# A change to a kernel

A Trainium2 kernel in raw Bass. Each change is traced through the code before it is run; then its result is given, and at the end why.

## The inputs

From the reference program:

~~~python
kernel_name = 'mk_cond_resid_d1_seqx_r4_55f2ae'
~~~

The reference program's inputs, by name, type and shape:

~~~text
x: float32 [128, 64, 256]
cond_256: float32 [128, 64]
L0_cond_Wq: float32 [256, 256]
L0_cond_Wk: float32 [256, 256]
L0_cond_Wv: float32 [256, 256]
L0_cond_Wo: float32 [256, 256]
L0_cond_g1w: float32 [256, 64]
L0_cond_g1b: float32 [256]
L0_cond_b1w: float32 [256, 64]
L0_cond_b1b: float32 [256]
L0_cond_g2w: float32 [256, 64]
L0_cond_g2b: float32 [256]
L0_cond_b2w: float32 [256, 64]
L0_cond_b2b: float32 [256]
L0_cond_gate_w: float32 [1024, 256]
L0_cond_hid_w: float32 [1024, 256]
L0_cond_out_w: float32 [256, 1024]
~~~

## The kernel

This version passes the check below. Parts that the changes do not touch are left out, as marked.

~~~python
from contextlib import ExitStack
import concourse.bass as bass
from concourse import mybir
ALU = mybir.AluOpType
ACT = mybir.ActivationFunctionType
AX_X = mybir.AxisListType.X
F32 = mybir.dt.float32
F32R = mybir.dt.float32r
P = 128
B, L, D = 128, 64, 256
DT = 64
HEADS, DH = 16, 16
HID = 4 * D
EPS = 1e-6
SEQS = 8
TOK = SEQS * L
TILES = B // SEQS
BLK = TOK // P
CH = D // P
PAIRS = HEADS // 2
ROWS = 2 * DH
CHUNKS = HID // P
TOGETHER = P // ROWS
ROUNDS = PAIRS // TOGETHER
KEPT = 4
FILL_K, FILL_STEP = 8, 4
GATE, HIDDEN, Y, PAIR = 0, 1, 2, 4
def conditioned_block(nc, x, xT, condT, modT, attW, gateT, hidT, outT, consts, out):
    x_t = x.rearrange("(t k s) l c -> t (s l) k c", k=BLK, s=P // L)
    out_t = out.rearrange("(t k s) l c -> t (s l) k c", k=BLK, s=P // L)
    with ExitStack() as ctx:
        def sb(name, shape, dt=F32):
            return ctx.enter_context(nc.sbuf_tensor(name, shape, dt))
        def sem(name):
            return ctx.enter_context(nc.semaphore(name))
        ps = ctx.enter_context(nc.psum_tensor("ps", [P, 8, 512], F32))
# ... lines 37 to 47 left out
        hid_w_lo = sb("hid_w_lo", [P, CH, HID], F32R)
        out_w_hi = sb("out_w_hi", [P, CHUNKS, D], F32R)
        out_w_lo = sb("out_w_lo", [P, CHUNKS, D], F32R)
        cond_sb = sb("cond_sb", [DT, B])
        result = sb("result", [P, BLK, D])
        mod_w = result[0:DT, :, :]
        mod = sb("mod", [P, 4, CH, B])
        eps = sb("eps", [P, BLK])
        minus_half = sb("minus_half", [P, BLK])
        x_in = sb("x_in", [P, BLK, D])
        ms1 = sb("ms1", [P, BLK])
        mse1 = sb("mse1", [P, BLK])
        inv1 = sb("inv1", [P, BLK])
        squares = sb("squares", [P, BLK, D])
        xT_in = sb("xT_in", [P, CH, TOK])
        inv1_rows = nc.dram_tensor("inv1_rows", (BLK, P), F32, kind="Internal").ap()
        inv1_all = sb("inv1_all", [P, TOK])
        xn1 = sb("xn1", [P, CH, TOK])
        xn1_hi = sb("xn1_hi", [P, CH, TOK], F32R)
        xn1_lo = sb("xn1_lo", [P, CH, TOK], F32R)
        queries = sb("queries", [P, CH, TOK])
        keys = sb("keys", [P, CH, SEQS, 2, L])
        values = sb("values", [P, SEQS, PAIRS, ROWS])
        row_max = sb("row_max", [P, TOGETHER, SEQS])
        probs = sb("probs", [P, TOGETHER, TOK])
        sums = sb("sums", [P, TOGETHER, SEQS])
        recip = sb("recip", [P, TOGETHER, SEQS])
        probsT = sb("probsT", [P, TOGETHER, TOK])
        attT_hi = sb("attT_hi", [P, 2, TOK], F32R)
        attT_lo = sb("attT_lo", [P, 2, TOK], F32R)
        x_res = sb("x_res", [P, BLK, D])
        x_plus_x1 = sb("x_plus_x1", [P, BLK, D])
        x1 = shared[:, 2, :].rearrange("p (k n) -> p k n", k=BLK)
        ms2 = sb("ms2", [P, BLK])
        mse2 = sb("mse2", [P, BLK])
        inv2 = sb("inv2", [P, BLK])
        x_scaled2 = shared[:, 0, :].rearrange("p (k n) -> p k n", k=BLK)
        xn2 = shared[:, 1, :].rearrange("p (c n) -> p c n", c=CH)
        xn2_hi = sb("xn2_hi", [P, CH, TOK], F32R)
        xn2_lo = sb("xn2_lo", [P, CH, TOK], F32R)
        act_g = shared[:, 3, 0:TOK]
        h = sb("h", [P, 2, TOK])
        h_hi = sb("h_hi", [P, KEPT, TOK], F32R)
        h_lo = sb("h_lo", [P, KEPT, TOK], F32R)
        consts_in, mod_in, att_w_in, gate_w_in, hid_w_in, out_w_in = map(
            sem, ["consts_in", "mod_in", "att_w_in", "gate_w_in", "hid_w_in", "out_w_in"])
        w_hi_done, w_split = sem("w_hi_done"), sem("w_split")
        mod_mm, mod_done, table_loaded, powers_set = map(sem, ["mod_mm", "mod_done", "table_loaded", "powers_set"])
        x_loaded, xT_loaded, x_res_done, stored = sem("x_loaded"), sem("xT_loaded"), sem("x_res_done"), sem("stored")
        inv1_out, inv1_in, inv1_mm = sem("inv1_out"), sem("inv1_in"), sem("inv1_mm")
        ms1_done, mse1_done, inv1_done, scaled1 = map(sem, ["ms1_done", "mse1_done", "inv1_done", "scaled1"])
        gained1, xn1_first, xn1_second, xn1_hi_done, xn1_lo_done = map(
            sem, ["gained1", "xn1_first", "xn1_second", "xn1_hi_done", "xn1_lo_done"])
        q_mm, q_act_done, q_dve_done, k_mm, k_act_done, k_dve_done, v_mm, v_act_done, v_dve_done = map(
            sem, ["q_mm", "q_act_done", "q_dve_done", "k_mm", "k_act_done", "k_dve_done", "v_mm", "v_act_done",
                  "v_dve_done"])
        score_mm, max_done, shift_done, exp_done, summed, recip_done, divided, probsT_mm, probsT_done = map(
            sem, ["score_mm", "max_done", "shift_done", "exp_done", "summed", "recip_done", "divided", "probsT_mm",
                  "probsT_done"])
        pv_mm, zeros_set = sem("pv_mm"), sem("zeros_set")
        attT_hi_done, attT_lo_done, proj_mm, x1_done, sum_done = map(
            sem, ["attT_hi_done", "attT_lo_done", "proj_mm", "x1_done", "sum_done"])
        ms2_done, mse2_done, inv2_done, scaled2, scaled2_rest = map(
            sem, ["ms2_done", "mse2_done", "inv2_done", "scaled2", "scaled2_rest"])
        xT2_done, gained2, xn2_first, xn2_second, xn2_hi_done, xn2_lo_first, xn2_lo_second = map(
            sem, ["xT2_done", "gained2", "xn2_first", "xn2_second", "xn2_hi_done", "xn2_lo_first", "xn2_lo_second"])
        gate_mm, hid_mm, tanh_done, silu_done, h_done, h_hi_done, h_lo_done, down_mm, result_done = map(
            sem, ["gate_mm", "hid_mm", "tanh_done", "silu_done", "h_done", "h_hi_done", "h_lo_done",
                  "down_mm", "result_done"])
        def wait(eng, semaphore, count):
            if not isinstance(count, int) or count > 0:
                eng.wait_ge(semaphore, count)
        def over_tiles(eng, iteration):
            iteration(0, attend=True, mlp=False, finish=False, ahead=True)
            iteration(1, attend=True, mlp=True, finish=False, ahead=True)
            with eng.Fori(2, TILES - 1) as t:
                iteration(t, attend=True, mlp=True, finish=True, ahead=True)
            iteration(TILES - 1, attend=True, mlp=True, finish=True, ahead=False)
            iteration(TILES, attend=False, mlp=True, finish=True, ahead=False)
            iteration(TILES + 1, attend=False, mlp=False, finish=True, ahead=False)
        def alone(t):
            return isinstance(t, int) and t == 0
        def bank_of(t, p):
            return GATE + p % TOGETHER if alone(t) and p >= TOGETHER else PAIR + p % TOGETHER
        def q_bank(u, c):
            return HIDDEN if alone(u) else PAIR + 3 * c
        def k_bank(u, c):
            return (GATE, Y)[c] if alone(u) else PAIR + 1 - c
        def v_bank(u, half):
            return Y + half if alone(u) else PAIR + half
        def att_bank(t, r):
            return PAIR + 2 if r else PAIR if alone(t) else HIDDEN
        def values_of(u, seq, head):
            return ps[seq * L:(seq + 1) * L, v_bank(u, 0):v_bank(u, 0) + 2, :].rearrange(
                "p a (k n h d) -> p (a k) n h d", k=2, h=2, d=DH)[:, :, :, head, :]
        def value_rows(seq, head):
            return values[head * L:(head + 1) * L, :, :, :].rearrange(
                "p (k s) n c -> p k s n c", s=2)[:, :, seq, :, head * DH:(head + 1) * DH]
        block = ctx.enter_context(nc.Block())
        @block.sync
        def _(sp):
            sp.dma_start(x_in[:, :, :], x_t[0]).then_inc(x_loaded, 16)
            sp.dma_start(xT_in[:, :, :], xT[0]).then_inc(xT_loaded, 16)
            sp.dma_start(mod_w, modT).then_inc(mod_in, 16)
            sp.dma_start(raw[:, 0, :], attW).then_inc(att_w_in, 16)
            sp.dma_start(raw[:, 1, :].rearrange("p (c n) -> p c n", c=CH),
                         gateT.rearrange("(c p) n -> p c n", p=P)).then_inc(gate_w_in, 16)
            sp.wait_ge(w_split, 2)
            sp.dma_start(raw[:, 0, :].rearrange("p (c n) -> p c n", c=CH),
                         hidT.rearrange("(c p) n -> p c n", p=P)).then_inc(hid_w_in, 16)
            sp.wait_ge(w_split, 3)
            sp.dma_start(raw[:, 1, :].rearrange("p (j n) -> p j n", j=CHUNKS),
                         outT.rearrange("(j p) n -> p j n", p=P)).then_inc(out_w_in, 16)
            def iteration(t, attend, mlp, finish, ahead):
                if ahead:
                    sp.wait_ge(scaled1, t + 1)
                    sp.dma_start(xT_in[:, :, :], xT[t + 1]).then_inc(xT_loaded, 16)
                if finish and (attend or mlp):
                    sp.wait_ge(result_done, 2 * (t - 1))
                    sp.dma_start(out_t[t - 2], result[:, :, :]).then_inc(stored, 16)
                if finish and not (attend or mlp):
                    for half in range(2):
                        blocks = slice(2 * half, 2 * half + 2)
                        sp.wait_ge(result_done, 2 * (t - 1) - 1 + half)
                        sp.dma_start(out_t[t - 2, :, blocks, :], result[:, blocks, :]).then_inc(stored, 16)
                if ahead:
                    sp.wait_ge(x_res_done, t + 1)
                    sp.wait_ge(ms1_done, t + 1)
                    sp.dma_start(x_in[:, :, :], x_t[t + 1]).then_inc(x_loaded, 16)
                    sp.wait_ge(inv1_done, t + 2)
                    sp.dma_start(inv1_rows.rearrange("k p -> p k"), inv1[:, :],
                                 allow_slow_non_contiguous=True).then_inc(inv1_out, 16)
                    sp.wait_ge(inv1_out, 16 * t + 16)
                    sp.dma_start(inv1_all[:, :], inv1_rows.rearrange("k p -> (k p)").unsqueeze(0).to_broadcast([P, TOK])
                                 ).then_inc(inv1_in, 16)
            over_tiles(sp, iteration)
            sp.wait_ge(stored, 16 * (TILES + 1))
        @block.gpsimd
        def _(pool):
            pool.memset(eps[:, :], EPS).then_inc(powers_set, 1)
            pool.memset(minus_half[:, :], -0.5).then_inc(powers_set, 1)
            pool.memset(values[:, :, :, :], 0.0).then_inc(zeros_set, 1)
            pool.wait_ge(powers_set, 2)
            def inverse_rms(u, ms, ms_done, mse, mse_done, inv, inv_done, read, count):
                pool.wait_ge(ms_done, u + 1)
                nc.gpsimd.tensor_tensor(mse[:, :], ms[:, :], eps[:, :], ALU.add).then_inc(mse_done, 1)
                pool.wait_ge(mse_done, u + 1)
                wait(pool, read, count)
                nc.gpsimd.tensor_tensor(inv[:, :], mse[:, :], minus_half[:, :], ALU.pow).then_inc(inv_done, 1)
            def low_norm1(u, c):
                pool.wait_ge(xn1_hi_done, CH * u + c + 1)
                wait(pool, v_mm, 2 * u)
                nc.gpsimd.tensor_tensor(xn1_lo[:, c, :], xn1[:, c, :], xn1_hi[:, c, :].bitcast(F32),
                                        ALU.subtract).then_inc(xn1_lo_done, 1)
            def low_norm2(u):
                pool.wait_ge(xn2_hi_done, CH * u + 1)
                wait(pool, hid_mm, CHUNKS * u)
                nc.gpsimd.tensor_tensor(xn2_lo[:, 0, :], xn2[:, 0, :], xn2_hi[:, 0, :].bitcast(F32),
                                        ALU.subtract).then_inc(xn2_lo_first, 1)
            def low_hidden(u, j):
                pool.wait_ge(h_hi_done, CHUNKS * u + j + 1)
                wait(pool, down_mm, CHUNKS * u + j - KEPT + 1)
                nc.gpsimd.tensor_tensor(h_lo[:, j % KEPT, :], h[:, j % 2, :], h_hi[:, j % KEPT, :].bitcast(F32),
                                        ALU.subtract).then_inc(h_lo_done, 1)
            def divide(t, p):
                pool.wait_ge(recip_done, PAIRS * t + p + 1)
                own = probs[:, p % TOGETHER, :].rearrange("p (b k) -> p b k", k=L)
                nc.gpsimd.tensor_tensor(own, own, recip[:, p % TOGETHER, :].unsqueeze(2).to_broadcast([P, SEQS, L]),
                                        ALU.mult).then_inc(divided, 1)
            inverse_rms(0, ms1, ms1_done, mse1, mse1_done, inv1, inv1_done, scaled1, 0)
            def low_weights(n, lo, hi, piece):
                pool.wait_ge(w_hi_done, n + 2)
                nc.gpsimd.tensor_tensor(lo, raw[:, piece, :], hi.bitcast(F32), ALU.subtract).then_inc(w_split, 1)
            pool.wait_ge(scaled1, 1)
            for part in range(2):
                pool.wait_ge(w_hi_done, part + 1)
                nc.gpsimd.tensor_tensor(att_w_lo[:, 2 * part:2 * part + 2, :, :].rearrange("p m c n -> p (m c n)"),
                                        raw[:, 0, part * HID:(part + 1) * HID],
                                        att_w_hi[:, 2 * part:2 * part + 2, :, :].rearrange(
                                            "p m c n -> p (m c n)").bitcast(F32), ALU.subtract).then_inc(w_split, 1)
            low_weights(1, gate_w_lo[:, :, :].rearrange("p c n -> p (c n)"),
                        gate_w_hi[:, :, :].rearrange("p c n -> p (c n)"), 1)
            def low_hid_weights():
                low_weights(2, hid_w_lo[:, :, :].rearrange("p c n -> p (c n)"),
                            hid_w_hi[:, :, :].rearrange("p c n -> p (c n)"), 0)
            def low_out_weights():
                low_weights(3, out_w_lo[:, :, :].rearrange("p j n -> p (j n)"),
                            out_w_hi[:, :, :].rearrange("p j n -> p (j n)"), 1)
            def next_inverse(t):
                inverse_rms(t + 1, ms1, ms1_done, mse1, mse1_done, inv1, inv1_done, inv1_out, 16 * t)
            def inverse2(t):
                wait(pool, scaled2_rest, t)
                inverse_rms(t, ms2, ms2_done, mse2, mse2_done, inv2, inv2_done, scaled2, t)
            def sum_of_inputs(u):
                pool.wait_ge(x1_done, 2 * u + 2)
                wait(pool, result_done, 2 * u)
                nc.gpsimd.tensor_tensor(x_plus_x1[:, :, :], x1[:, :, :], x_res[:, :, :], ALU.add).then_inc(sum_done, 1)
            def first_tile(t, ahead):
                u = t - 1
# ... lines 247 to 306 left out
            def after_last(t, finish):
                u = t - 1
                low_hidden(u, 0)
                low_hidden(u, 1)
                low_hidden(u, 2)
                sum_of_inputs(u)
                low_hidden(u, 3)
                low_hidden(u, 4)
                low_hidden(u, 5)
                low_hidden(u, 6)
                low_hidden(u, 7)
            def iteration(t, attend, mlp, finish, ahead):
                if not mlp and attend:
                    first_tile(t, ahead)
                elif not attend and mlp:
                    after_last(t, finish)
                elif not attend:
                    pass
                elif ahead:
                    steady_tile(t, finish, ahead)
                else:
                    last_tile(t, finish, ahead)
            over_tiles(pool, iteration)
        @block.scalar
        def _(act):
            act.dma_start(cond_sb[:, :], condT).then_inc(mod_in, 16)
            act.dma_start(consts_sb[:, :], consts).then_inc(consts_in, 16)
            act.wait_ge(powers_set, 2)
            nc.scalar.activation(ms1[:, :], minus_half[:, :], ACT.Square).then_inc(table_loaded, 1)
            act.wait_ge(table_loaded, 1)
            def high_weights(n, landed, count, hi, piece):
                act.wait_ge(landed, count)
                nc.scalar.copy(hi, raw[:, piece, :]).then_inc(w_hi_done, 1)
            def mean_squares(u, src, ready, counts, trash, read, ms, ms_done):
                wait(act, read[0], read[1])
                for k in range(BLK):
                    if k % 2 == 0:
                        act.wait_ge(ready, counts[k // 2])
                    last = nc.scalar.activation(trash[:, k, :], src[:, k, :], ACT.Square, scale=float(D) ** -0.5,
                                                accum_out=ms[:, k:k + 1])
                last.then_inc(ms_done, 1)
            def second_norm(u, m, src, ready, xn, done):
                act.wait_ge(ready[0], ready[1])
                for b in range(SEQS):
                    tok = slice(b * L, (b + 1) * L)
                    last = nc.scalar.activation(xn[:, 1, tok], src[:, tok], ACT.Identity,
                                                bias=mod[:, m + 1, 1, bass.ds(u * SEQS + b, 1)],
                                                scale=mod[:, m, 1, bass.ds(u * SEQS + b, 1)])
                last.then_inc(done, 1)
            def second_norm1(u):
                second_norm(u, 0, xn1[:, 1, :], (scaled1, u + 1), xn1, xn1_second)
            def second_norm2(u):
                wait(act, xn2_lo_second, u)
                second_norm(u, 2, ps[:, HIDDEN, :], (xT2_done, CH * u + CH), xn2, xn2_second)
            def squares1(u):
                mean_squares(u, x_in, x_loaded, (16 * u + 16, 16 * u + 16), squares, (inv1_done, u), ms1, ms1_done)
            def squares2(u):
                mean_squares(u, x1, x1_done, (2 * u + 1, 2 * u + 2), x_scaled2, (xT2_done, CH * u), ms2, ms2_done)
            def high_norm1(u, c):
                act.wait_ge((xn1_first, xn1_second)[c], u + 1)
                wait(act, v_mm, 2 * u)
                nc.scalar.copy(xn1_hi[:, c, :], xn1[:, c, :]).then_inc(xn1_hi_done, 1)
            def high_norm2(u, c):
                act.wait_ge((xn2_first, xn2_second)[c], u + 1)
                wait(act, hid_mm, CHUNKS * u)
                nc.scalar.copy(xn2_hi[:, c, :], xn2[:, c, :]).then_inc(xn2_hi_done, 1)
            def first_keys(u):
                act.wait_ge(k_mm, CH * u + 1)
                for head in range(2):
                    last = nc.scalar.activation(keys[:, 0, :, head, :],
                                                ps[:, k_bank(u, 0), :].rearrange("p (b q) -> p b q", q=L), ACT.Copy,
                                                scale=head_mask[:, head:head + 1])
                last.then_inc(k_act_done, 1)
            def first_queries(u):
                act.wait_ge(q_mm, CH * u + 1)
                nc.scalar.copy(queries[:, 0, :], ps[:, q_bank(u, 0), :]).then_inc(q_act_done, 1)
            def first_values(u):
                act.wait_ge(v_mm, 2 * u + 2)
                wait(act, pv_mm, ROUNDS * u)
                if alone(u):
                    act.wait_ge(zeros_set, 1)
                for head in range(2):
                    last = nc.scalar.copy(value_rows(0, head), values_of(u, 0, head))
                last.then_inc(v_act_done, 1)
            def tanh(u, j):
                act.wait_ge(gate_mm, CHUNKS * u + j + 1)
                wait(act, h_done, CHUNKS * u + j)
                nc.scalar.activation(act_g[:, :], ps[:, GATE, :], ACT.Tanh, scale=0.5).then_inc(tanh_done, 1)
            def high_hidden(u, j):
                act.wait_ge(h_done, CHUNKS * u + j + 1)
                wait(act, down_mm, CHUNKS * u + j - KEPT + 1)
                nc.scalar.copy(h_hi[:, j % KEPT, :], h[:, j % 2, :]).then_inc(h_hi_done, 1)
            def exp(t, p):
                act.wait_ge(shift_done, PAIRS * t + p + 1)
                own = probs[:, p % TOGETHER, :]
                nc.scalar.activation(own, own, ACT.Exp).then_inc(exp_done, 1)
            def keep_transposed(t, p):
                act.wait_ge(probsT_mm, PAIRS * t + p + 1)
                wait(act, pv_mm, ROUNDS * t + p // TOGETHER)
                nc.scalar.copy(probsT[:, p % TOGETHER, :], ps[:, bank_of(t, p), :]).then_inc(probsT_done, 1)
            def high_attention(t, r):
                act.wait_ge(pv_mm, ROUNDS * t + r + 1)
                wait(act, proj_mm, 2 * t)
                nc.scalar.copy(attT_hi[:, r, :], ps[:, att_bank(t, r), :]).then_inc(attT_hi_done, 1)
# ... lines 411 to 415 left out
            act.wait_ge(consts_in, 16)
            act.wait_ge(mod_done, 2 * CH)
            second_norm1(0)
            for c in range(CH):
# ... lines 420 to 423 left out
            def high_hid_weights():
                high_weights(2, hid_w_in, 16, hid_w_hi[:, :, :].rearrange("p c n -> p (c n)"), 0)
            def high_out_weights():
                high_weights(3, out_w_in, 16, out_w_hi[:, :, :].rearrange("p j n -> p (j n)"), 1)
            def scale_second(t):
                act.wait_ge(inv2_done, t + 1)
                act.wait_ge(ms2_done, t + 1)
                for k in range(BLK // 2):
                    last = nc.scalar.activation(x_scaled2[:, k, :], x1[:, k, :], ACT.Copy, scale=inv2[:, k:k + 1])
                last.then_inc(scaled2, 1)
            def keep_input(t):
                wait(act, sum_done, t)
                act.wait_ge(x_loaded, 16 * t + 16)
                nc.scalar.copy(x_res[:, :, :], x_in[:, :, :]).then_inc(x_res_done, 1)
# ... lines 438 to 582 left out
            def iteration(t, attend, mlp, finish, ahead):
                if not mlp and attend:
                    first_tile(t, ahead)
                elif not attend and mlp:
                    after_last(t, finish)
                elif not attend:
                    pass
                elif ahead:
                    steady_tile(t, finish, ahead)
                else:
                    last_tile(t, finish, ahead)
            over_tiles(act, iteration)
        @block.vector
        def _(dve):
            def scale_rows(u):
                dve.wait_ge(xT_loaded, 16 * u + 16)
                if alone(u):
                    dve.wait_ge(inv1_mm, 1)
                    factors = ps[:, PAIR, :]
                else:
                    dve.wait_ge(inv1_in, 16 * u)
                    factors = inv1_all[:, :]
                wait(dve, xn1_lo_done, CH * u)
                nc.vector.tensor_tensor(xn1[:, :, :], xT_in[:, :, :], factors.unsqueeze(1).to_broadcast([P, CH, TOK]),
                                        ALU.mult).then_inc(scaled1, 1)
            def scale_second_rest(t):
                dve.wait_ge(inv2_done, t + 1)
                for k in range(BLK // 2, BLK):
                    last = nc.vector.tensor_scalar(x_scaled2[:, k, :], x1[:, k, :], inv2[:, k:k + 1], None, ALU.mult)
                last.then_inc(scaled2_rest, 1)
            def of_sequences(m, c, u):
                return mod[:, m, c, bass.ds(u * SEQS, SEQS)].unsqueeze(2).to_broadcast([P, SEQS, L])
            def gain(u, m, src, ready, xn, gained):
                dve.wait_ge(ready[0], ready[1])
                nc.vector.tensor_tensor(xn[:, 0, :].rearrange("p (b q) -> p b q", q=L),
                                        src.rearrange("p (b q) -> p b q", q=L),
                                        of_sequences(m, 0, u), ALU.mult).then_inc(gained, 1)
            def add_shift(u, m, xn, gained, done):
                dve.wait_ge(gained, u + 1)
                dst = xn[:, 0, :].rearrange("p (b q) -> p b q", q=L)
                nc.vector.tensor_tensor(dst, dst, of_sequences(m, 0, u), ALU.add).then_inc(done, 1)
            def first_norm1(u):
                gain(u, 0, xn1[:, 0, :], (scaled1, u + 1), xn1, gained1)
                add_shift(u, 1, xn1, gained1, xn1_first)
            def first_norm2(u):
                wait(dve, xn2_lo_first, u)
                gain(u, 2, ps[:, GATE, :], (xT2_done, CH * u + 1), xn2, gained2)
                add_shift(u, 3, xn2, gained2, xn2_first)
            def low_norm2(u):
                dve.wait_ge(xn2_hi_done, CH * u + 2)
                wait(dve, hid_mm, CHUNKS * u)
                nc.vector.tensor_tensor(xn2_lo[:, 1, :], xn2[:, 1, :], xn2_hi[:, 1, :].bitcast(F32),
                                        ALU.subtract).then_inc(xn2_lo_second, 1)
            def second_keys(u):
                dve.wait_ge(k_mm, CH * u + 2)
                for head in range(2):
                    last = nc.vector.tensor_scalar(
                        keys[:, 1, :, head, :], ps[:, k_bank(u, 1), :].rearrange("p (b q) -> p b q", q=L),
                        head_mask[:, head:head + 1], None, ALU.mult)
                last.then_inc(k_dve_done, 1)
            def second_queries(u):
                dve.wait_ge(q_mm, CH * u + 2)
                nc.vector.tensor_copy(queries[:, 1, :], ps[:, q_bank(u, 1), :]).then_inc(q_dve_done, 1)
            def second_values(u):
                dve.wait_ge(v_mm, 2 * u + 2)
                wait(dve, pv_mm, ROUNDS * u)
                if alone(u):
                    dve.wait_ge(zeros_set, 1)
                for head in range(2):
                    last = nc.vector.tensor_copy(value_rows(1, head), values_of(u, 1, head))
                last.then_inc(v_dve_done, 1)
            def row_maxima(t, p):
                dve.wait_ge(score_mm, ROUNDS * t + p // TOGETHER + 1)
                nc.vector.tensor_reduce(row_max[:, p % TOGETHER, :],
                                        ps[:, bank_of(t, p), :].rearrange("p (b k) -> p b k", k=L),
                                        AX_X, ALU.max).then_inc(max_done, 1)
            def shift(t, p):
                dve.wait_ge(max_done, PAIRS * t + p + 1)
                wait(dve, probsT_mm, PAIRS * t + p - TOGETHER + 1)
                nc.vector.tensor_tensor(probs[:, p % TOGETHER, :].rearrange("p (b k) -> p b k", k=L),
                                        ps[:, bank_of(t, p), :].rearrange("p (b k) -> p b k", k=L),
                                        row_max[:, p % TOGETHER, :].unsqueeze(2).to_broadcast([P, SEQS, L]),
                                        ALU.subtract).then_inc(shift_done, 1)
            def reciprocals(t, p):
                dve.wait_ge(exp_done, PAIRS * t + p + 1)
                nc.vector.tensor_reduce(sums[:, p % TOGETHER, :],
                                        probs[:, p % TOGETHER, :].rearrange("p (b k) -> p b k", k=L),
                                        AX_X, ALU.add).then_inc(summed, 1)
                dve.wait_ge(summed, PAIRS * t + p + 1)
                wait(dve, divided, PAIRS * t + p - TOGETHER + 1)
                nc.vector.reciprocal(recip[:, p % TOGETHER, :], sums[:, p % TOGETHER, :]).then_inc(recip_done, 1)
            def low_attention(t, r):
                dve.wait_ge(attT_hi_done, ROUNDS * t + r + 1)
                wait(dve, proj_mm, 2 * t)
                nc.vector.tensor_tensor(attT_lo[:, r, :], ps[:, att_bank(t, r), :], attT_hi[:, r, :].bitcast(F32),
                                        ALU.subtract).then_inc(attT_lo_done, 1)
            def silu(u, j):
                dve.wait_ge(tanh_done, CHUNKS * u + j + 1)
                nc.vector.scalar_tensor_tensor(act_g[:, :], act_g[:, :], 1.0, ps[:, GATE, :],
                                               ALU.add, ALU.mult).then_inc(silu_done, 1)
            def hidden(u, j):
                dve.wait_ge(silu_done, CHUNKS * u + j + 1)
                dve.wait_ge(hid_mm, CHUNKS * u + j + 1)
                wait(dve, h_lo_done, CHUNKS * u + j - 1)
                nc.vector.scalar_tensor_tensor(h[:, j % 2, :], act_g[:, :], 0.5, ps[:, HIDDEN, :],
                                               ALU.mult, ALU.mult).then_inc(h_done, 1)
            def results(u):
                if isinstance(u, int) and u < 0:
                    return
                dve.wait_ge(down_mm, CHUNKS * (u + 1))
                dve.wait_ge(sum_done, u + 1)
                wait(dve, stored, 16 * u)
                for half in range(2):
                    nc.vector.tensor_tensor(result[:, 2 * half:2 * half + 2, :],
                                            ps[:, Y + half, :].rearrange("p (k n) -> p k n", k=2),
                                            x_plus_x1[:, 2 * half:2 * half + 2, :], ALU.add).then_inc(result_done, 1)
            def add_biases(norm):
                dve.wait_ge(consts_in, 16)
                dve.wait_ge(mod_mm, 2 * CH * (norm + 1))
                for m in (2 * norm, 2 * norm + 1):
                    for c in range(CH):
                        at = ((m % 2) * CH + c) * B
                        nc.vector.tensor_scalar(mod[:, m, c, :], ps[:, Y + norm, at:at + B],
                                                mod_bias[:, m * CH + c:m * CH + c + 1], None,
                                                ALU.add).then_inc(mod_done, 1)
                dve.wait_ge(mod_done, 2 * CH * (norm + 1))
            scale_rows(0)
            add_biases(0)
# ... lines 711 to 716 left out
            def maxima_and_shift(t, p):
                row_maxima(t, p)
                shift(t, p)
            def act_and_gate(u, j):
                silu(u, j)
                hidden(u, j)
            def first_residual(t):
                wait(dve, sum_done, t)
                wait(dve, ms2_done, t)
                if isinstance(t, int) and t == 0:
                    dve.wait_ge(w_split, 5)
                dve.wait_ge(x_res_done, t + 1)
                for half in range(2):
                    dve.wait_ge(proj_mm, 2 * t + half + 1)
                    nc.vector.tensor_tensor(x1[:, 2 * half:2 * half + 2, :],
                                            ps[:, PAIR + 2 + half, :].rearrange("p (k n) -> p k n", k=2),
                                            x_res[:, 2 * half:2 * half + 2, :], ALU.add).then_inc(x1_done, 1)
# ... lines 734 to 772 left out
            def steady_tile(t, finish, ahead):
# ... lines 774 to 797 left out
                hidden(u, 4)
                row_maxima(t, 4)
                row_maxima(t, 5)
                shift(t, 4)
                row_maxima(t, 6)
                shift(t, 5)
                reciprocals(t, 4)
                row_maxima(t, 7)
                shift(t, 6)
                low_attention(t, 0)
                reciprocals(t, 5)
                scale_rows(t + 1)
                reciprocals(t, 6)
                first_norm1(t + 1)
                silu(u, 5)
                shift(t, 7)
                hidden(u, 5)
                reciprocals(t, 7)
                silu(u, 6)
                low_attention(t, 1)
                second_queries(t + 1)
# ... lines 819 to 895 left out
            def iteration(t, attend, mlp, finish, ahead):
                if not mlp and attend:
                    first_tile(t, ahead)
                elif not attend and mlp:
                    after_last(t, finish)
                elif not attend:
                    results(t - 2)
                elif ahead:
                    steady_tile(t, finish, ahead)
                else:
                    last_tile(t, finish, ahead)
            over_tiles(dve, iteration)
        @block.tensor
        def _(pe):
            def three_passes(dst, a_hi, a_lo, b_hi, b_lo, first, last, skip=False):
                nc.tensor.matmul(dst, a_hi, b_hi, start=first, stop=False, skip_group_check=skip)
                nc.tensor.matmul(dst, a_hi, b_lo, start=False, stop=False, skip_group_check=skip)
                return nc.tensor.matmul(dst, a_lo, b_hi, start=False, stop=last, skip_group_check=skip)
            def spread_factors():
                pe.wait_ge(inv1_done, 1)
                for k in range(BLK):
                    last = nc.tensor.transpose(ps[:, PAIR, k * P:(k + 1) * P],
                                               inv1[:, k:k + 1].to_broadcast([P, P]), ident)
                last.then_inc(inv1_mm, 1)
            def transpose_norm2(u, c):
                pe.wait_ge(scaled2, u + 1)
                pe.wait_ge(scaled2_rest, u + 1)
                pe.wait_ge(x1_done, 2 * u + 2)
                wait(pe, h_done, CHUNKS * u)
                if alone(u):
                    pe.wait_ge(probsT_done, TOGETHER + 2)
                for k in range(BLK):
                    last = nc.tensor.transpose(ps[:, GATE + c, k * P:(k + 1) * P],
                                               x_scaled2[:, k, c * P:(c + 1) * P], ident)
                last.then_inc(xT2_done, 1)
            def channel_major(m, c, dst):
                w = slice(c * P, (c + 1) * P)
                for i in range(CH):
                    nc.tensor.matmul(dst, att_w_hi[:, m, i, w], xn1_hi[:, i, :], start=i == 0, stop=False)
                    nc.tensor.matmul(dst, att_w_lo[:, m, i, w], xn1_hi[:, i, :], start=False, stop=False)
                for i in range(CH):
                    last = nc.tensor.matmul(dst, att_w_hi[:, m, i, w], xn1_lo[:, i, :], start=False, stop=i == CH - 1)
                return last
            def keep_clock_up(products, bank=Y + 1):
                for n in range(products):
                    nc.tensor.matmul(ps[:, bank, :], att_w_hi[:, 0, 0, 0:P],
                                     att_w_hi[:, 1, :, :].rearrange("p c n -> p (c n)"), start=True, stop=True)
            def project_q(u, c):
                if alone(u):
                    pe.wait_ge(xn1_lo_done, CH)
                    wait(pe, q_act_done, c)
                else:
                    pe.wait_ge(xn1_lo_done, CH * u + CH)
                    pe.wait_ge(probsT_done, PAIRS * (u - 1) + (TOGETHER + 1, PAIRS)[c])
                    if isinstance(u, int) and u == 1:
                        pe.wait_ge(attT_lo_done, 1)
                channel_major(0, c, ps[:, q_bank(u, c), :]).then_inc(q_mm, 1)
            def project_k(u, c):
                if alone(u):
                    pe.wait_ge(xn1_lo_done, CH)
                elif c == 0:
                    pe.wait_ge(xn1_lo_done, CH * u + CH)
                    pe.wait_ge(probsT_done, PAIRS * (u - 1) + TOGETHER + 2)
                else:
                    pe.wait_ge(q_act_done, u + 1)
                channel_major(1, c, ps[:, k_bank(u, c), :]).then_inc(k_mm, 1)
            def project_v(u, half):
                if not alone(u):
                    pe.wait_ge((k_dve_done, k_act_done)[half], u + 1)
                else:
                    pe.wait_ge(w_split, 2)
                    pe.wait_ge(mod_done, 4 * CH)
                    if half == 0:
                        pe.wait_ge(k_dve_done, 1)
# ... lines 970 to 976 left out
            def scores(t, r):
                if alone(t):
                    pe.wait_ge((k_act_done, k_dve_done)[r], 1)
                    pe.wait_ge((q_act_done, q_dve_done)[r], 1)
                    if r == 1:
                        pe.wait_ge(v_act_done, 1)
                        pe.wait_ge(v_dve_done, 1)
                elif r == 0:
                    pe.wait_ge(k_act_done, t + 1)
                    pe.wait_ge(k_dve_done, t + 1)
                    pe.wait_ge(q_act_done, t + 1)
                    pe.wait_ge(q_dve_done, t + 1)
                    pe.wait_ge(v_act_done, t + 1)
                    pe.wait_ge(v_dve_done, t + 1)
                    pe.wait_ge(x1_done, 2 * t)
                else:
                    pe.wait_ge(probsT_done, PAIRS * t + TOGETHER)
                for b in range(SEQS):
                    k, seq = divmod(b, 2)
                    for g in range(TOGETHER):
                        rows = slice(g * ROWS, g * ROWS + ROWS)
                        last = nc.tensor.matmul(ps[seq * L:(seq + 1) * L, bank_of(t, TOGETHER * r + g),
                                                   k * P:(k + 1) * P],
                                                queries[rows, r, b * L:(b + 1) * L],
                                                keys[rows, r, b, :, :].rearrange("p h q -> p (h q)"),
                                                start=True, stop=True)
                last.then_inc(score_mm, 1)
            def transpose_probs(t, p):
                pe.wait_ge(divided, PAIRS * t + p + 1)
                for k in range(BLK):
                    last = nc.tensor.transpose(ps[:, bank_of(t, p), k * P:(k + 1) * P],
                                               probs[:, p % TOGETHER, k * P:(k + 1) * P], ident)
                last.then_inc(probsT_mm, 1)
            def values_probs(t, r):
                pe.wait_ge(probsT_done, PAIRS * t + TOGETHER * (r + 1))
                if r == 0:
                    if alone(t):
                        pe.wait_ge(v_act_done, 1)
                        pe.wait_ge(v_dve_done, 1)
                    else:
                        pe.wait_ge(h_done, CHUNKS * (t - 1) + 5)
                for b in range(SEQS):
                    tok = slice(b * L, (b + 1) * L)
                    for g in range(TOGETHER):
                        last = nc.tensor.matmul(ps[g * ROWS:(g + 1) * ROWS, att_bank(t, r), tok],
                                                values[:, b, TOGETHER * r + g, :], probsT[:, g, tok],
                                                start=True, stop=True)
                last.then_inc(pv_mm, 1)
            def gate(u, j):
                wait(pe, silu_done, CHUNKS * u + j)
                if j == 0:
                    if alone(u):
                        pe.wait_ge(w_split, 5)
                    pe.wait_ge(xn2_hi_done, CH * u + CH)
                w = slice(j * P, (j + 1) * P)
                for i in range(CH):
                    nc.tensor.matmul(ps[:, GATE, :], gate_w_hi[:, i, w], xn2_hi[:, i, :], start=i == 0, stop=False)
                    nc.tensor.matmul(ps[:, GATE, :], gate_w_lo[:, i, w], xn2_hi[:, i, :], start=False, stop=False)
                if j == 0:
                    pe.wait_ge(xn2_lo_first, u + 1)
                    pe.wait_ge(xn2_lo_second, u + 1)
                for i in range(CH):
                    last = nc.tensor.matmul(ps[:, GATE, :], gate_w_hi[:, i, w], xn2_lo[:, i, :], start=False,
                                            stop=i == CH - 1)
                last.then_inc(gate_mm, 1)
            def hid(u, j, attend=True):
                wait(pe, h_done, CHUNKS * u + j)
                if j == 5 and attend:
                    pe.wait_ge(attT_lo_done, ROUNDS * (u + 1) + 1)
                w = slice(j * P, (j + 1) * P)
                for i in range(CH):
                    nc.tensor.matmul(ps[:, HIDDEN, :], hid_w_hi[:, i, w], xn2_hi[:, i, :], start=i == 0, stop=False)
                    nc.tensor.matmul(ps[:, HIDDEN, :], hid_w_lo[:, i, w], xn2_hi[:, i, :], start=False, stop=False)
                for i in range(CH):
                    last = nc.tensor.matmul(ps[:, HIDDEN, :], hid_w_hi[:, i, w], xn2_lo[:, i, :], start=False,
                                            stop=i == CH - 1)
                last.then_inc(hid_mm, 1)
            def down(u, j):
                pe.wait_ge(h_lo_done, CHUNKS * u + j + 1)
                if j == 0:
                    wait(pe, result_done, 2 * u)
                for k in range(BLK):
                    tok = slice(k * P, (k + 1) * P)
                    last = three_passes(ps[:, Y + k // 2, (k % 2) * D:(k % 2) * D + D],
                                        h_hi[:, j % KEPT, tok], h_lo[:, j % KEPT, tok],
                                        out_w_hi[:, j, :], out_w_lo[:, j, :],
                                        j == 0 and k % 2 == 0, j == CHUNKS - 1, skip=True)
                last.then_inc(down_mm, 1)
            def gains_and_shifts(norm):
                for m in (2 * norm, 2 * norm + 1):
                    for c in range(CH):
                        at = ((m % 2) * CH + c) * B
                        nc.tensor.matmul(ps[:, Y + norm, at:at + B], mod_w[:, m, c * P:(c + 1) * P], cond_sb[:, :],
                                         start=True, stop=True).then_inc(mod_mm, 1)
            pe.wait_ge(mod_in, 2 * 16)
            gains_and_shifts(0)
            pe.wait_ge(consts_in, 16)
            spread_factors()
            gains_and_shifts(1)
            pe.wait_ge(w_hi_done, 1)
            keep_clock_up(FILL_K, HIDDEN)
            pe.wait_ge(w_split, 1)
            project_k(0, 0)
            project_q(0, 0)
            def project_out(t, ahead):
                pe.wait_ge(attT_lo_done, ROUNDS * t + ROUNDS)
                if ahead:
                    pe.wait_ge(q_dve_done, t + 2)
                for k in range(BLK):
                    tok = slice(k * P, (k + 1) * P)
                    for c in range(CH):
                        last = three_passes(ps[:, PAIR + 2 + k // 2, (k % 2) * D:(k % 2) * D + D],
                                            attT_hi[:, c, tok], attT_lo[:, c, tok],
                                            att_w_hi[:, 3, c, :], att_w_lo[:, 3, c, :], c == 0, c == CH - 1)
                    if k % 2:
                        last.then_inc(proj_mm, 1)
            def first_tile(t, ahead):
                u = t - 1
                project_k(0, 1)
                scores(t, 0)
                project_v(0, 1)
                project_v(0, 0)
                transpose_probs(t, 0)
                project_q(0, 1)
                transpose_probs(t, 1)
                scores(t, 1)
                transpose_probs(t, 2)
                transpose_probs(t, 3)
                values_probs(t, 0)
                transpose_probs(t, 4)
                transpose_probs(t, 5)
                transpose_probs(t, 6)
                transpose_probs(t, 7)
                values_probs(t, 1)
                project_q(t + 1, 0)
                project_q(t + 1, 1)
                project_k(t + 1, 0)
                project_out(t, ahead)
                project_k(t + 1, 1)
# ... lines 1116 to 1119 left out
            def steady_tile(t, finish, ahead):
# ... lines 1121 to 1128 left out
                hid(u, 2)
                transpose_probs(t, 0)
                transpose_probs(t, 1)
                gate(u, 3)
                hid(u, 3)
                transpose_probs(t, 2)
                transpose_probs(t, 3)
                gate(u, 4)
                hid(u, 4)
                scores(t, 1)
                values_probs(t, 0)
                gate(u, 5)
                down(u, 1)
                down(u, 2)
                down(u, 3)
                down(u, 4)
                hid(u, 5)
                transpose_probs(t, 4)
                transpose_probs(t, 5)
# ... lines 1148 to 1152 left out
                project_k(t + 1, 0)
                values_probs(t, 1)
                project_q(t + 1, 1)
                gate(u, 7)
# ... lines 1157 to 1166 left out
            def last_tile(t, finish, ahead):
# ... lines 1168 to 1176 left out
                transpose_probs(t, 1)
                gate(u, 3)
                hid(u, 3)
                transpose_probs(t, 2)
                transpose_probs(t, 3)
                gate(u, 4)
                scores(t, 1)
                hid(u, 4)
                gate(u, 5)
                values_probs(t, 0)
                down(u, 0)
                down(u, 1)
                transpose_probs(t, 4)
                transpose_probs(t, 5)
                hid(u, 5)
                gate(u, 6)
                transpose_probs(t, 6)
                transpose_probs(t, 7)
                hid(u, 6)
                values_probs(t, 1)
                gate(u, 7)
                project_out(t, ahead)
# ... lines 1199 to 1233 left out
            def iteration(t, attend, mlp, finish, ahead):
                if not mlp and attend:
                    first_tile(t, ahead)
                elif not attend and mlp:
                    after_last(t, finish)
                elif not attend:
                    pass
                elif ahead:
                    steady_tile(t, finish, ahead)
                else:
                    last_tile(t, finish, ahead)
            over_tiles(pe, iteration)
_NAMES = ["x", "xT", "condT", "modT", "attT", "gateT", "hidT", "outT", "consts"]
def kernel(**inputs):
# ... lines 1248 to 1264 left out
    for name in _NAMES:
        v = np.ascontiguousarray(laid[name])
        arrays[f"in_{name}"] = v
        args.append(nc.dram_tensor(f"in_{name}", v.shape, mybir.dt.from_np(v.dtype), kind="ExternalInput").ap())
    args.append(nc.dram_tensor("out_0", (B, L, D), F32, kind="ExternalOutput").ap())
# ... lines 1270 to 1273 left out
~~~

## The check

Each version is built for the chip and then run in the instruction-level simulator with its race detector on. The run must end, and the outputs must be finite and agree with the reference within bounds. A version can fail by a data race, a semaphore race, a deadlock, NaN or inf, wrong values, a read of memory that it has not written, or a refusal by the build. The simulator fills memory that was never written with NaN and refuses most reads of bytes that still belong to an earlier tile.

## Change 1, to the kernel above

~~~diff
--- before.py
+++ after.py
@@ -60,8 +60,6 @@
         inv1 = sb("inv1", [P, BLK])
         squares = sb("squares", [P, BLK, D])
         xT_in = sb("xT_in", [P, CH, TOK])
-        inv1_rows = nc.dram_tensor("inv1_rows", (BLK, P), F32, kind="Internal").ap()
-        inv1_all = sb("inv1_all", [P, TOK])
         xn1 = sb("xn1", [P, CH, TOK])
         xn1_hi = sb("xn1_hi", [P, CH, TOK], F32R)
         xn1_lo = sb("xn1_lo", [P, CH, TOK], F32R)
@@ -94,7 +92,7 @@
         w_hi_done, w_split = sem("w_hi_done"), sem("w_split")
         mod_mm, mod_done, table_loaded, powers_set = map(sem, ["mod_mm", "mod_done", "table_loaded", "powers_set"])
         x_loaded, xT_loaded, x_res_done, stored = sem("x_loaded"), sem("xT_loaded"), sem("x_res_done"), sem("stored")
-        inv1_out, inv1_in, inv1_mm = sem("inv1_out"), sem("inv1_in"), sem("inv1_mm")
+        inv1_mm = sem("inv1_mm")
         ms1_done, mse1_done, inv1_done, scaled1 = map(sem, ["ms1_done", "mse1_done", "inv1_done", "scaled1"])
         gained1, xn1_first, xn1_second, xn1_hi_done, xn1_lo_done = map(
             sem, ["gained1", "xn1_first", "xn1_second", "xn1_hi_done", "xn1_lo_done"])
@@ -174,12 +172,6 @@
                     sp.wait_ge(x_res_done, t + 1)
                     sp.wait_ge(ms1_done, t + 1)
                     sp.dma_start(x_in[:, :, :], x_t[t + 1]).then_inc(x_loaded, 16)
-                    sp.wait_ge(inv1_done, t + 2)
-                    sp.dma_start(inv1_rows.rearrange("k p -> p k"), inv1[:, :],
-                                 allow_slow_non_contiguous=True).then_inc(inv1_out, 16)
-                    sp.wait_ge(inv1_out, 16 * t + 16)
-                    sp.dma_start(inv1_all[:, :], inv1_rows.rearrange("k p -> (k p)").unsqueeze(0).to_broadcast([P, TOK])
-                                 ).then_inc(inv1_in, 16)
             over_tiles(sp, iteration)
             sp.wait_ge(stored, 16 * (TILES + 1))
         @block.gpsimd
@@ -214,7 +206,7 @@
                 own = probs[:, p % TOGETHER, :].rearrange("p (b k) -> p b k", k=L)
                 nc.gpsimd.tensor_tensor(own, own, recip[:, p % TOGETHER, :].unsqueeze(2).to_broadcast([P, SEQS, L]),
                                         ALU.mult).then_inc(divided, 1)
-            inverse_rms(0, ms1, ms1_done, mse1, mse1_done, inv1, inv1_done, scaled1, 0)
+            inverse_rms(0, ms1, ms1_done, mse1, mse1_done, inv1, inv1_done, inv1_mm, 0)
             def low_weights(n, lo, hi, piece):
                 pool.wait_ge(w_hi_done, n + 2)
                 nc.gpsimd.tensor_tensor(lo, raw[:, piece, :], hi.bitcast(F32), ALU.subtract).then_inc(w_split, 1)
@@ -234,7 +226,7 @@
                 low_weights(3, out_w_lo[:, :, :].rearrange("p j n -> p (j n)"),
                             out_w_hi[:, :, :].rearrange("p j n -> p (j n)"), 1)
             def next_inverse(t):
-                inverse_rms(t + 1, ms1, ms1_done, mse1, mse1_done, inv1, inv1_done, inv1_out, 16 * t)
+                inverse_rms(t + 1, ms1, ms1_done, mse1, mse1_done, inv1, inv1_done, inv1_mm, t + 1)
             def inverse2(t):
                 wait(pool, scaled2_rest, t)
                 inverse_rms(t, ms2, ms2_done, mse2, mse2_done, inv2, inv2_done, scaled2, t)
@@ -596,12 +588,8 @@
         def _(dve):
             def scale_rows(u):
                 dve.wait_ge(xT_loaded, 16 * u + 16)
-                if alone(u):
-                    dve.wait_ge(inv1_mm, 1)
-                    factors = ps[:, PAIR, :]
-                else:
-                    dve.wait_ge(inv1_in, 16 * u)
-                    factors = inv1_all[:, :]
+                dve.wait_ge(inv1_mm, u + 1)
+                factors = ps[:, PAIR if alone(u) else HIDDEN, :]
                 wait(dve, xn1_lo_done, CH * u)
                 nc.vector.tensor_tensor(xn1[:, :, :], xT_in[:, :, :], factors.unsqueeze(1).to_broadcast([P, CH, TOK]),
                                         ALU.mult).then_inc(scaled1, 1)
@@ -911,10 +899,15 @@
                 nc.tensor.matmul(dst, a_hi, b_hi, start=first, stop=False, skip_group_check=skip)
                 nc.tensor.matmul(dst, a_hi, b_lo, start=False, stop=False, skip_group_check=skip)
                 return nc.tensor.matmul(dst, a_lo, b_hi, start=False, stop=last, skip_group_check=skip)
-            def spread_factors():
-                pe.wait_ge(inv1_done, 1)
+            def spread_factors(u):
+                pe.wait_ge(inv1_done, u + 1)
+                if not alone(u):
+                    wait(pe, h_done, CHUNKS * (u - 2) + 5)
+                if isinstance(u, int) and u == 1:
+                    pe.wait_ge(q_dve_done, 1)
+                    pe.wait_ge(mod_done, 2 * CH)
                 for k in range(BLK):
-                    last = nc.tensor.transpose(ps[:, PAIR, k * P:(k + 1) * P],
+                    last = nc.tensor.transpose(ps[:, PAIR if alone(u) else HIDDEN, k * P:(k + 1) * P],
                                                inv1[:, k:k + 1].to_broadcast([P, P]), ident)
                 last.then_inc(inv1_mm, 1)
             def transpose_norm2(u, c):
@@ -1007,7 +1000,7 @@
                     last = nc.tensor.transpose(ps[:, bank_of(t, p), k * P:(k + 1) * P],
                                                probs[:, p % TOGETHER, k * P:(k + 1) * P], ident)
                 last.then_inc(probsT_mm, 1)
-            def values_probs(t, r):
+            def values_probs(t, r, ahead=True):
                 pe.wait_ge(probsT_done, PAIRS * t + TOGETHER * (r + 1))
                 if r == 0:
                     if alone(t):
@@ -1015,6 +1008,8 @@
                         pe.wait_ge(v_dve_done, 1)
                     else:
                         pe.wait_ge(h_done, CHUNKS * (t - 1) + 5)
+                        if ahead:
+                            pe.wait_ge(scaled1, t + 2)
                 for b in range(SEQS):
                     tok = slice(b * L, (b + 1) * L)
                     for g in range(TOGETHER):
@@ -1071,7 +1066,7 @@
             pe.wait_ge(mod_in, 2 * 16)
             gains_and_shifts(0)
             pe.wait_ge(consts_in, 16)
-            spread_factors()
+            spread_factors(0)
             gains_and_shifts(1)
             pe.wait_ge(w_hi_done, 1)
             keep_clock_up(FILL_K, HIDDEN)
@@ -1103,6 +1098,7 @@
                 transpose_probs(t, 2)
                 transpose_probs(t, 3)
                 values_probs(t, 0)
+                spread_factors(t + 1)
                 transpose_probs(t, 4)
                 transpose_probs(t, 5)
                 transpose_probs(t, 6)
@@ -1135,6 +1131,7 @@
                 transpose_probs(t, 3)
                 gate(u, 4)
                 hid(u, 4)
+                spread_factors(t + 1)
                 scores(t, 1)
                 values_probs(t, 0)
                 gate(u, 5)
@@ -1183,7 +1180,7 @@
                 scores(t, 1)
                 hid(u, 4)
                 gate(u, 5)
-                values_probs(t, 0)
+                values_probs(t, 0, False)
                 down(u, 0)
                 down(u, 1)
                 transpose_probs(t, 4)
~~~

### Trace

1. The diff, hunk by hunk:
- `inv1_rows` (DRAM) and `inv1_all` (SBUF, 2 KiB per partition) go.
- Semaphores `inv1_out` and `inv1_in` go; `inv1_mm` stays.
- SP loses two DMAs and three waits per tile (`inv1_done` and `inv1_out`, with the latter's increments).
- Pool: both `inverse_rms` calls for norm 1 now guard `inv1` by `inv1_mm`, counts 0 and t+1.
- DVE: `scale_rows(u)` waits `inv1_mm` u+1 and reads `ps` bank PAIR (4) for u=0, otherwise HIDDEN (1).
- PE: `spread_factors(u)` takes a tile index, with waits on `inv1_done`, `h_done`, and for u=1 on `q_dve_done` and `mod_done`.
- PE: `values_probs` gains `ahead=True` and a wait on `scaled1` t+2.
- PE: `spread_factors(t + 1)` is placed after `values_probs(t, 0)` in the first tile and before `scores(t, 1)` in the steady tile; the last tile passes False.

2. Removed names. Are any waits left on `inv1_out` or `inv1_in`? The printed users were SP's block, `next_inverse` and `scale_rows`; all three are replaced. `inv1_mm` is still created. SBUF use falls.

3. Operand legality. `nc.tensor.transpose(ps[:, HIDDEN, k*P:(k+1)*P], inv1[:, k:k+1].to_broadcast([P, P]), ident)` has the shape of the former call, with only the bank changed. Four slices of 128 fp32 fill one 2 KiB bank. The DVE multiply takes `xT_in` from SBUF and `factors` from PSUM, so just one tensor input lies in PSUM, which the Trainium skill's PSUM page allows for VectorE. Legal.

4. Reuse of `inv1`. Pool `next_inverse(t)` writes `inv1` for tile t+1 after `wait(pool, inv1_mm, t+1)`. `spread_factors(0)` gives 1 and `spread_factors(t)` gives t+1, on the last transpose. TensorE matmuls complete in program order, so that increment covers all four transposes. For t=0 the count is 1, for t=1 it is 2, for t=14 it is 15. The old values are therefore read before the overwrite. The new values reach PE through `pe.wait_ge(inv1_done, u + 1)`: with u=1 it is 2, matching the second inverse. Closed on both sides.

5. First tile, bank HIDDEN. `spread_factors(1)`: the `h_done` count is 8·(−1)+5 = −3, which `wait` skips. Who used bank 1 before? `q_bank(0, c)` is HIDDEN for both chunks. `project_q(0, 1)` waits `q_act_done` 1 before overwriting the ACT-read chunk, and the spread waits `q_dve_done` 1 for the DVE read. `keep_clock_up(FILL_K, HIDDEN)` is also PE. `values_probs(0, 0)` writes `att_bank(0, 0)` = PAIR, not HIDDEN. Nothing is open before the write.

6. First tile, who overwrites the factors afterwards? The next PE write into HIDDEN could be `transpose_norm2(0, 1)`, bank GATE+1 = 1. It has no `scaled1` wait of its own, so is the DVE read ordered ahead? `project_q(1, 0)` on PE waits `xn1_lo_done` 4. Pool raises that after `xn1_hi_done`, which follows `xn1_first` and `xn1_second`, and both follow `scaled1` 2. In the printed order that call stands before `project_out`, and `transpose_norm2` needs `x1_done`, which needs `proj_mm`. The read is covered.

7. First tile, does `scale_rows(1)` wait on something behind it? It needs `inv1_mm` 2, from a spread before `transpose_probs(0, 4)`. That spread needs `ms1_done` 2, hence SP's reload of `x_in`, hence `x_res_done` 1 from ACT's `keep_input(0)`. The first-tile orders on ACT, Pool and DVE are left out, so this chain cannot be checked fully. In count terms, `scaled1` stands at 2 once tile 0 is through.

8. Steady tile, bank HIDDEN before the spread. With t=1, u=2: `h_done` must be 8·0+5 = 5, which is `hidden(0, 4)`, the DVE read of what `hid(0, 4)` wrote. With a middle t=8, the count is 8·7+5 = 61, again chunk 4 of the tile in the MLP. So the spread does not overwrite a live product.

9. Steady tile, the factors must outlive `values_probs(t, 0)`, whose output is `att_bank(t, 0)` = HIDDEN. The new line is `pe.wait_ge(scaled1, t + 2)`. At t=1 that asks for 3. `scale_rows(0)` gave 1, `scale_rows(1)` gave 2, and `scale_rows(2)`, called in steady tile 1 on DVE, gives 3. Where does that call stand on the DVE queue?

10. The printed DVE order in `steady_tile` is `hidden(u, 4)`, `row_maxima(t, 4)`, `row_maxima(t, 5)`, `shift(t, 4)`, `row_maxima(t, 6)`, `shift(t, 5)`, `reciprocals(t, 4)`, `row_maxima(t, 7)`, `shift(t, 6)`, `low_attention(t, 0)`, `reciprocals(t, 5)`, `scale_rows(t + 1)`. So `low_attention(t, 0)` stands ahead of the scaling. What does it wait for?
- `dve.wait_ge(attT_hi_done, ROUNDS * t + r + 1)`: at t=1, r=0 this is 3.
- Tile 0 leaves `attT_hi_done` at 2. The third increment comes from ACT `high_attention(1, 0)`.
- That begins with `act.wait_ge(pv_mm, ROUNDS * t + r + 1)`, also 3.
- `pv_mm` is 2 after tile 0; the third comes from the last matmul of `values_probs(1, 0)` on PE.
- `values_probs(1, 0)` waits `scaled1` 3 before its first matmul.
- `scaled1` 3 comes from `scale_rows(2)`, behind `low_attention(1, 0)` on the same DVE queue.

11. Can anything break the ring? Could `scaled1` get its third increment elsewhere? The only `then_inc(scaled1, 1)` is in `scale_rows`. An extra call in the unseen DVE lines would have put counts such as `scaled1` u+1 out of step in the passing version. Could `attT_hi_done` reach 3 without the PE product? Its only increment shown is in `high_attention`, behind `pv_mm`. The diff moves no DVE line. Is `ahead` false here? The steady call is `values_probs(t, 0)`, so `ahead=True`, and `alone(1)` is false. DVE waits block its queue in program order, and so do PE's. The ring closes: PE on DVE, DVE on ACT, ACT on PE.

12. Before the change, `values_probs(1, 0)` needed only `probsT_done` and `h_done` 5, both from work ahead of `low_attention(t, 0)`, so the same DVE order had no cycle.

13. The last tile passes False. `last_tile` has no spread, and a `scaled1` of t+2 = 17 would never arrive since only 16 scalings exist. That argument is right but is not reached.

14. Weighing. The new accesses to bank HIDDEN are ordered on the lines printed, and no race was found in tile 0. The cycle at t=1 holds on every schedule: `values_probs(1, 0)` → `scaled1` 3 → `scale_rows(2)` behind `low_attention(1, 0)` → `attT_hi_done` 3 → `pv_mm` 3 → `values_probs(1, 0)`. The forecast is that the run stops in the second tile with PE, ACT and DVE waiting on one another. An earlier stall in the unseen tile-0 order would be the same kind of failure.

Verdict before the run: it deadlocks (chance of passing: 2 in 100).

### Result

The version failed with a data race.

~~~text
PsumBankConflict: PSUM bank conflict (core 0): PE WRITE(ps) and the earlier DVE READ(ps) both use PSUM bank 1, partitions 0-31, and nothing orders them: the earlier instruction is DVE instruction #38 and engine PE is only synchronized with DVE instructions through #36.
Prior Instruction I-1398 : DVE TensorTensor wait:S[probsT_mm]>=2 out=[dt.float32@probs_set+512:[[2048, 128], [1, 512]]] in=[dt.float32@ps_set+512:[[4096, 128], [1, 512]], dt.float32@row_max_set+8:[[32, 128], [1, 8], [0, 64]]] op=AluOpType.subtract  update:S[shift_done]++1
Current Instruction I-2337 :  PE Matmult wait:S[mod_done]>=4 out=[dt.float32@ps_set+512:[[4096, 128], [1, 128]]] in=[dt.float32@consts_sb_set:[[138, 128], [1, 128]], dt.float32@inv1_set:[[4, 128], [0, 128]]] start_tensor_calc=True stop_tensor_calc=True is_transpose=True tile_size=(128, 128) tile_position=(0, 0) 
~~~

## Trying a fix

In the message DVE I-1398 is `shift(0, 5)`: it waits `probsT_mm` 2 and reads bank 1, since `bank_of(0, 5)` is GATE + 1. PE I-2337, the first transpose of `spread_factors(1)`, writes bank 1. PE is ordered after DVE #36 only, not #38. `scores(0, 1)` put pair 5 there before `values_probs(0, 0)`, so a wait on the read alone would still leave `transpose_probs(0, 5)` to overwrite the factors. Tile 0 needs another bank. PAIR + 1 is free: `values_probs(0, 0)` waited for `probsT_done` 4, and its next write, `project_k(1, 0)`, waits for `xn1_lo_done` 4, which follows `scaled1` 2. Steps 9 to 11 found a second fault, the ring through `low_attention(t, 0)`. There the scaling must precede every wait on `pv_mm`, so it goes before `reciprocals(t, 4)`.

~~~diff
--- before.py
+++ after.py
@@ -134,4 +134,6 @@
         def v_bank(u, half):
             return Y + half if alone(u) else PAIR + half
+        def factor_bank(u):
+            return PAIR if alone(u) else PAIR + 1 if isinstance(u, int) and u == 1 else HIDDEN
         def att_bank(t, r):
             return PAIR + 2 if r else PAIR if alone(t) else HIDDEN
@@ -590,5 +592,5 @@
                 dve.wait_ge(xT_loaded, 16 * u + 16)
                 dve.wait_ge(inv1_mm, u + 1)
-                factors = ps[:, PAIR if alone(u) else HIDDEN, :]
+                factors = ps[:, factor_bank(u), :]
                 wait(dve, xn1_lo_done, CH * u)
                 nc.vector.tensor_tensor(xn1[:, :, :], xT_in[:, :, :], factors.unsqueeze(1).to_broadcast([P, CH, TOK]),
@@ -790,4 +792,5 @@
                 row_maxima(t, 6)
                 shift(t, 5)
+                scale_rows(t + 1)
                 reciprocals(t, 4)
                 row_maxima(t, 7)
@@ -795,5 +798,4 @@
                 low_attention(t, 0)
                 reciprocals(t, 5)
-                scale_rows(t + 1)
                 reciprocals(t, 6)
                 first_norm1(t + 1)
@@ -908,5 +910,5 @@
                     pe.wait_ge(mod_done, 2 * CH)
                 for k in range(BLK):
-                    last = nc.tensor.transpose(ps[:, PAIR if alone(u) else HIDDEN, k * P:(k + 1) * P],
+                    last = nc.tensor.transpose(ps[:, factor_bank(u), k * P:(k + 1) * P],
                                                inv1[:, k:k + 1].to_broadcast([P, P]), ident)
                 last.then_inc(inv1_mm, 1)
@@ -1132,6 +1134,6 @@
                 gate(u, 4)
                 hid(u, 4)
+                scores(t, 1)
                 spread_factors(t + 1)
-                scores(t, 1)
                 values_probs(t, 0)
                 gate(u, 5)
~~~

Bank 5 has no reader or writer between the tile-0 spread and `scaled1` 2. In steady tiles DVE reaches the scaling after shifts that need only `scores(t, 1)` and `probsT_mm` 8t + 2, so the ring is open. Scores now precede the spread, which asks less of the ACT and Pool orders. The risk is in left-out lines: a `squares1(t + 1)` or `next_inverse(t)` standing after work for pair 4 or later could still block. A pass is likely. Chance of passing: 77 in 100.

The patched version passed the check.

The run confirms the two repairs together, not on a chip: factors in bank 5 in tile 0, and no ring. That cures both and keeps the change. "must precede every wait on `pv_mm`" is too strong: the ring asks only that the scaling stand ahead of `low_attention(t, 0)`. Whether a place between `reciprocals(t, 4)` and that call would do as well turns on ACT and Pool lines that are left out. "would still leave" holds only if the unseen DVE order does not scale first. No run tested the spread's move alone. For u = 1 the `q_dve_done` and `mod_done` waits are left over.

## Why change 1 failed

The deciding rule is that two engines may not touch one PSUM bank and quadrant unordered, even for a read; it comes from the message and the Trainium skill's PSUM page. Before the change the factors of tile 1 reached DVE through `inv1_rows` and `inv1_all`, so no PSUM bank was borrowed in the middle of tile 0. A chip would be harmed too: it may raise `PSUM_COLLISION`, and the factors can overwrite scores not yet read.

The second fault has its own rule: a wait may not ask for work that its waiter's queue holds back through other engines. The `inv1_all` path also kept PE free of any wait on `scaled1` in `values_probs`. With that wait in place, the scaling has to stand ahead of `low_attention(t, 0)` on DVE.

The trace in hindsight. Step 5 went wrong. It asked who used bank 1, looked at `q_bank`, `keep_clock_up` and `att_bank(0, 0)`, and concluded "Nothing is open before the write". It never evaluated `GATE + p % TOGETHER if alone(t) and p >= TOGETHER`, though the printed order has `scores(t, 1)` before the spread and `transpose_probs(t, 5)` after it.

Step 6 repeated the omission: it passed over `transpose_probs(0, 5)` as the next PE write into HIDDEN and built its argument for a later writer. Step 14's "no race was found in tile 0" rests on both, and its sentence that the new accesses to bank HIDDEN "are ordered on the lines printed" is false: nothing printed orders the spread after `shift(0, 5)`. Step 1 also miscounts: SP loses two waits per tile, on `inv1_done` and `inv1_out`, not three, which does not affect the fault.

Steps 9 to 11, which decide the second fault, recount correctly. The race in tile 0 stopped the run before that ring could show. The patched version reorders those calls and ran to its end, which fits the ring, but no run stopped in it.

To carry over. When a change puts new data into a PSUM bank, evaluate every bank function at the special first tile as well as in the steady loop, and list each writer and reader of that bank on both sides of the inserted call.
